# A change to a kernel

A Trainium2 kernel in Tile for eight cores. Each change is traced through the code before it is run; then its result is given, and at the end why.

## The inputs

From the reference program:

~~~python
kernel_name = 'mk_adj_resnorm_d2_adj_64_15752b'
def setup_float32(seed: int = 0):
    np.random.seed(seed)
    _w = jnp.asarray
    def _rec_inputs():
        import jax
        import jax.numpy as jnp
        _gk = jax.random.key(0)
        x = -0.0005207 + 1.001 * jax.random.normal(jax.random.fold_in(_gk, 1), (16, 1024, 64), jnp.float32)
        _w = (1.0 + jnp.arange(1024, dtype=jnp.float32)) ** -0.5
        _w = _w / _w.mean()
        _pij = jnp.clip(0.015625 * _w[:, None] * _w[None, :], 0.0, 1.0)
        _a = jax.random.uniform(jax.random.fold_in(_gk, 2), (1024, 1024)) < _pij
        _a = jnp.logical_or(_a, jnp.swapaxes(_a, -1, -2))
        _a = jnp.logical_or(_a, jnp.eye(1024, dtype=bool))
        _af = _a.astype(jnp.float32)
        _af = _af * jax.random.uniform(jax.random.fold_in(_gk, 3), (1024, 1024), jnp.float32, 0.05, 1)
        adj = _af
        return x, adj
    x, adj = _rec_inputs()
    def _L0_gnn_setup():
        import jax, jax.numpy as jnp
        import numpy as np
        B, N, C_IN, C_OUT = (16, 2048, 64, 64)
        key = jax.random.key(0)
        ks = jax.random.split(key, 7)
        scale = 1.0 / np.sqrt(C_IN)
        return {'x': jax.random.normal(ks[0], (B, N, C_IN), dtype=jnp.float32), 'adj': jax.random.uniform(ks[1], (N, N), dtype=jnp.float32), 'Wq': jax.random.normal(ks[2], (C_OUT, C_IN), dtype=jnp.float32) * scale, 'bq': jax.random.normal(ks[3], (C_OUT,), dtype=jnp.float32) * scale, 'Wk': jax.random.normal(ks[4], (C_OUT, C_IN), dtype=jnp.float32) * scale, 'bk': jax.random.normal(ks[5], (C_OUT,), dtype=jnp.float32) * scale, 'Wv': jax.random.normal(ks[6], (C_OUT, C_IN), dtype=jnp.float32) * scale}
    _L0_gnn_all = _L0_gnn_setup()
    _L0_gnn_in = {k: v for k, v in _L0_gnn_all.items() if k in ('Wq', 'bq', 'Wk', 'bk', 'Wv', )}
    del _L0_gnn_all
    def _L1_gnn_setup():
        import jax, jax.numpy as jnp
        import numpy as np
        B, N, IN_SIZE, K, OUT = (32, 2048, 64, 2, 64)
        NUM_MATRICES = 2 * K + 1
        key = jax.random.key(0)
        k1, k2, k3, k4 = jax.random.split(key, 4)
        inputs_and_state = jax.random.normal(k1, (B, N, IN_SIZE), dtype=jnp.float32)
        support0 = jax.random.uniform(k2, (N, N), dtype=jnp.float32) / N
        support1 = jax.random.uniform(k3, (N, N), dtype=jnp.float32) / N
        fan_in, fan_out = (IN_SIZE * NUM_MATRICES, OUT)
        std = 1.414 * np.sqrt(2.0 / (fan_in + fan_out))
        weight = jax.random.normal(k4, (fan_in, fan_out), dtype=jnp.float32) * std
        bias = jnp.zeros((OUT,), dtype=jnp.float32)
        return {'inputs_and_state': inputs_and_state, 'support0': support0, 'support1': support1, 'weight': weight, 'bias': bias}
    _L1_gnn_all = _L1_gnn_setup()
    _L1_gnn_in = {k: v for k, v in _L1_gnn_all.items() if k in ('weight', 'bias', )}
    del _L1_gnn_all
    return {
        "x": x,
        "adj": adj,
        "L0_gnn_Wq": _L0_gnn_in["Wq"],
        "L0_gnn_bq": _L0_gnn_in["bq"],
        "L0_gnn_Wk": _L0_gnn_in["Wk"],
        "L0_gnn_bk": _L0_gnn_in["bk"],
        "L0_gnn_Wv": _L0_gnn_in["Wv"],
        "L1_gnn_weight": _L1_gnn_in["weight"],
        "L1_gnn_bias": _L1_gnn_in["bias"],
    }
def setup_inputs():
    return {k: jnp.asarray(v).astype(jnp.bfloat16) for k, v in setup_float32(0).items()}
~~~

## The kernel

This version passes the check below.

~~~python
from concourse import mybir
import concourse.bass as bass
from concourse.libnrt import CoreAddress, get_dma_mask_from_physical, logical_to_physical_core_id
from concourse.masks import make_identity
F32 = mybir.dt.float32
BF = mybir.dt.bfloat16
ACT = mybir.ActivationFunctionType
ALU = mybir.AluOpType
AX = mybir.AxisListType
GROUPS = (range(1, 4), range(4, 8))
def input_shard_spec():
    return {"x": (("core_a", "core_b", "hbm"), None, None)}
def kernel(tc, ins, outs):
    nc = tc.nc
    E = mybir.EngineType
    with (
        tc.tile_pool(name="const", bufs=1) as cp,
        tc.tile_pool(name="data", bufs=1) as dp,
        tc.tile_pool(name="small", bufs=2) as sp,
        tc.tile_pool(name="psM", bufs=1, space=bass.MemoryType.PSUM) as psM,
    ):
        adjT = [dp.tile([128, 8, 4, 128], BF, name=f"adjT{half}") for half in range(2)]
        every = [dp.tile([128, len(GROUPS[k % 2]), 256], BF, name=f"every{k}") for k in range(8)]
        with (
            tc.collective(replica_groups=[list(range(8))], shared_outs=[adjT[0][:], adjT[1][:], *(e[:] for e in every)], sems=11) as cc,
            tc.manual_schedule(engines={E.PE, E.DVE, E.Activation, E.Pool}),
        ):
            body(tc, ins, outs, cc, cp, dp, sp, psM, adjT, every)
def body(tc, ins, outs, cc, cp, dp, sp, psM, adjT, every):
    nc = tc.nc
    x, adj = ins["x"], ins["adj"]
    wq, wk, bk, wv = (ins["L0_gnn_" + k] for k in ("Wq", "Wk", "bk", "Wv"))
    w1, b1 = ins["L1_gnn_weight"], ins["L1_gnn_bias"]
    out = outs[0]
    ident = cp.tile([128, 128], BF, name="ident")
    make_identity(nc, ident[:])
    x_sb = dp.tile([128, 2, 8, 64], BF, name="x_sb")
    wqk = cp.tile([64, 3, 64], BF, name="wqk")
    bk_sb = cp.tile([64, 1], BF, name="bk_sb")
    w1_sb = cp.tile([128, 5, 64], BF, name="w1_sb")
    bias_bc = cp.tile([128, 64], BF, name="bias_bc")
    adj_sb = dp.tile([128, 1024], BF, name="adj_sb")
    xv = x.rearrange("b (p t) c -> p b t c", t=8)
    nc.sync.dma_start(out=x_sb[:, 0], in_=xv[:, 0])
    nc.scalar.dma_start(out=wqk[:, 0, :], in_=wq[:, :])
    nc.scalar.dma_start(out=wqk[:, 1, :], in_=wk[:, :])
    nc.scalar.dma_start(out=bk_sb[:, 0:1], in_=bk[:].rearrange("(p f) -> p f", f=1))
    pid = nc.sync.partition_id()
    nc.sync.dma_start(out=adj_sb[:], in_=adj.rearrange("(p t) m -> p t m", t=8)[:, bass.ds(pid, 1), :].rearrange("p t m -> p (t m)"))
    nc.sync.dma_start(out=x_sb[:, 1], in_=xv[:, 1])
    nc.sync.dma_start(out=wqk[:, 2, :], in_=wv[:, :])
    nc.scalar.preload_act_table_set("natural_log_exp_and_others")
    w1v = w1.rearrange("(k c) o -> c k o", c=64)
    nc.gpsimd.dma_start(out=w1_sb[0:64], in_=w1v)
    nc.gpsimd.dma_start(out=w1_sb[64:128], in_=w1v)
    nc.gpsimd.dma_start(out=bias_bc[:], in_=b1[:].rearrange("(f c) -> f c", f=1).broadcast_to([128, 64]))
    xz = [[dp.tile([128, 512], BF, name=f"xz{b}{h}") for h in range(2)] for b in range(2)]
    for b in range(2):
        for h in range(2):
            nc.gpsimd.memset(xz[b][h][64 - 64 * h : 128 - 64 * h, :], 0.0)
    warm = cp.tile([128, 512], BF, name="warm")
    nc.vector.memset(warm[:], 0.0)
    cen = cp.tile([128, 128], BF, name="cen")
    nc.vector.memset(cen[:], 0.0)
    nc.vector.memset(cen[0:64, 0:64], -1.0 / 64)
    nc.vector.memset(cen[64:128, 64:128], -1.0 / 64)
    ones2 = cp.tile([128, 128], BF, name="ones2")
    nc.vector.memset(ones2[:], 0.0)
    nc.vector.memset(ones2[0:64, 0:64], 1.0 / 64)
    nc.vector.memset(ones2[64:128, 64:128], 1.0 / 64)
    onesblk = cp.tile([128, 2], BF, name="onesblk")
    nc.vector.memset(onesblk[:], 0.0)
    nc.vector.memset(onesblk[0:64, 0:1], 1.0 / 64)
    nc.vector.memset(onesblk[64:128, 1:2], 1.0 / 64)
    eps = cp.tile([128, 1], F32, name="eps")
    nc.vector.memset(eps[:], 1e-5)
    wvblk = cp.tile([128, 128], BF, name="wvblk")
    nc.vector.memset(wvblk[:], 0.0)
    w3blk = cp.tile([128, 3, 128], BF, name="w3blk")
    nc.vector.memset(w3blk[:], 0.0)
    nc.vector.tensor_add(cen[:], cen[:], ident[:])
    at = cp.tile([128, 128], BF, name="at")
    dvec = cp.tile([128, 1], F32, name="dvec")
    xt = [dp.tile([128, 512], BF, name=f"xt{b}") for b in range(2)]
    gt = [dp.tile([128, 1024], BF, name=f"gt{b}") for b in range(2)]
    v_sb = dp.tile([128, 8, 2, 64], BF, name="v_sb")
    negm = cp.tile([128, 16], F32, name="negm")
    ssum = cp.tile([128, 16], F32, name="ssum")
    rsum = cp.tile([128, 16], F32, name="rsum")
    Ex = dp.tile([128, 16, 1024], BF, name="Ex")
    us = dp.tile([128, 16, 64], BF, name="us")
    u_sb = dp.tile([128, 2, 8, 64], F32, name="u_sb")
    slot = dp.tile([128, 2, 512], BF, name="slot")
    P = {}
    def bank(tag, dtype=F32, shape=(128, 512)):
        return psM.tile(list(shape), dtype, name=tag)
    def transpose_x(b, pst):
        P["xt"] = pst
        for i in range(4):
            nc.tensor.transpose(pst[:, i, :], x_sb[:, b, 2 * i : 2 * i + 2, :].rearrange("p h c -> p (h c)"), ident[:])
    def xt_out(b):
        nc.vector.tensor_copy(xt[b][:], P["xt"][:].rearrange("a t p -> a (t p)"))
        for h in range(2):
            nc.gpsimd.tensor_copy(xz[b][h][64 * h : 64 * h + 64, :], xt[b][64 * h : 64 * h + 64, :])
    def g_mm(b, h, psg):
        P["g", h] = psg
        nc.tensor.matmul(psg[:], lhsT=at[64 * h : 64 * h + 64, :], rhs=xt[b][64 * h : 64 * h + 64, :], start=True, stop=True)
    def g_out_act(b, h, lo, hi):
        nc.scalar.activation(gt[b][:, 512 * h + lo : 512 * h + hi], P["g", h][:, lo:hi], ACT.Identity, bias=dvec[:, 0:1])
    def g_out_dve(b, h, lo, hi):
        nc.vector.tensor_scalar(gt[b][:, 512 * h + lo : 512 * h + hi], P["g", h][:, lo:hi], dvec[:, 0:1], None, op0=ALU.add)
    def v_mm(b, tag):
        psv = P["v"] = bank(tag)
        for i in range(4):
            nc.tensor.matmul(psv[:, 128 * i : 128 * i + 128], lhsT=xt[b][:, 128 * i : 128 * i + 128], rhs=wvblk[:], start=True, stop=True, skip_group_check=True)
    def v_out(b):
        nc.scalar.copy(v_sb[:, :, b], P["v"][:].rearrange("p (t c) -> p t c", c=64))
    S = {}
    def heat(ps, n):
        nc.tensor.matmul(ps[:, 0:n], lhsT=warm[:, 0:128], rhs=warm[:, 0:n], start=True, stop=True)
    def s_mm(k, hot=0):
        b, t = divmod(k, 8)
        S[k] = ps = psS.tile([128, 1024], F32, name="S")
        col = 512 * (t % 2) + 128 * (t // 2)
        if hot:
            heat(ps, hot)
        for h in range(2):
            hs = slice(64 * h, 64 * h + 64) if k < 2 else slice(0, 128)
            nc.tensor.matmul(ps[:, 512 * h : 512 * h + 512], lhsT=gt[b][hs, col : col + 128], rhs=xz[b][h][:] if k > 1 else xt[b][hs, :], start=True, stop=True)
    def s_max(k):
        nc.vector.tensor_reduce(negm[:, k : k + 1], S[k][:], axis=AX.X, op=ALU.max, negate=True)
    def s_exp(k):
        nc.scalar.activation(Ex[:, k, :], S[k][:], ACT.Exp, bias=negm[:, k : k + 1], accum_out=ssum[:, k : k + 1])
    with tc.tile_pool(name="ps0", bufs=1, space=bass.MemoryType.PSUM) as ps0:
        t0 = [ps0.tile([128, 4, 128], BF, name="b0"), *(ps0.tile([128, 512], F32, name=f"b{k}") for k in range(1, 6))]
        for _ in range(5):
            heat(t0[3], 512)
        transpose_x(0, t0[0])
        xt_out(0)
        psw = t0[1]
        heat(t0[3], 256)
        for h in range(2):
            hs = slice(64 * h, 64 * h + 64)
            nc.tensor.matmul(psw[hs, 0:128], lhsT=wqk[:, 1], rhs=wqk[:, 0].unsqueeze(1).broadcast_to([64, 2, 64]), start=True, stop=True, skip_group_check=True)
        nc.vector.tensor_copy(at[:], psw[:, 0:128])
        heat(t0[3], 512)
        g_mm(0, 0, t0[4])
        g_mm(0, 1, t0[5])
        for h in range(2):
            hs = slice(64 * h, 64 * h + 64)
            nc.tensor.matmul(psw[hs, 192:193], lhsT=wqk[:, 0], rhs=bk_sb[:], start=True, stop=True, skip_group_check=True)
        nc.vector.tensor_copy(dvec[:], psw[:, 192:193])
        g_out_dve(0, 0, 0, 256)
        g_out_act(0, 1, 0, 256)
        g_out_dve(0, 0, 256, 512)
        def adj_block(half):
            pt = bank(("mm", "acc")[half], BF, (128, 4, 128))
            for t in range(4):
                nc.tensor.transpose(pt[:, t, :], adj_sb[:, 4 * half + t :: 8], ident[:])
            nc.scalar.copy(slot[:, half], pt[:].rearrange("m t n -> m (t n)"))
            if half == 0:
                g_out_act(0, 1, 256, 512)
            inc = cc.remote_dma_broadcast_einops(adjT[half][:].rearrange("m r t n -> m r (t n)"), slot[:, half], remote_sem=cc.sems[half], local_sem=cc.sems[10], repeat="R p f -> S p R f")
            cc.wait_inc(cc.sems[half], inc, acquire=[adjT[half][:]])
        adj_block(0)
        for h in range(2):
            hs = slice(64 * h, 64 * h + 64)
            nc.tensor.matmul(t0[2][hs, 0:64], lhsT=wqk[:, 2], rhs=cen[0:64, 0:64], start=True, stop=True, skip_group_check=True)
        for h in range(2):
            hs = slice(64 * h, 64 * h + 64)
            nc.scalar.copy(wvblk[hs, hs], t0[2][hs, 0:64])
    psS_cm = tc.tile_pool(name="psS", bufs=3, space=bass.MemoryType.PSUM, reuse_waits="tile")
    psS = psS_cm.__enter__()
    s_mm(0)
    s_max(0)
    adj_block(1)
    s_mm(1, 512)
    s_exp(0)
    transpose_x(1, bank("mm", BF, (128, 4, 128)))
    s_mm(2, 512)
    w3 = cp.tile([128, 4, 64], F32, name="w3")
    bias_c = cp.tile([128, 64], BF, name="bias_c")
    def w3_prep():
        w24 = cp.tile([128, 64], F32, name="w24")
        nc.gpsimd.tensor_add(w24[:], w1_sb[:, 2], w1_sb[:, 4])
        nc.gpsimd.tensor_add(w3[:, 0], w24[:], w24[:])
        nc.gpsimd.tensor_add(w3[:, 1], w1_sb[:, 1], w1_sb[:, 3])
        nc.gpsimd.tensor_sub(w3[:, 2], w1_sb[:, 0], w24[:])
        for h in range(2):
            hs = slice(64 * h, 64 * h + 64)
            nc.gpsimd.tensor_add(w3[hs, 2], w3[hs, 2], ident[hs, hs])
        nc.gpsimd.tensor_copy(w3[:, 3], bias_bc[:])
        fold = cp.tile([128, 4, 32], F32, name="fold")
        nc.gpsimd.tensor_add(fold[:], w3[:, :, 0:32], w3[:, :, 32:64])
        for n in (16, 8, 4, 2, 1):
            nc.gpsimd.tensor_add(fold[:, :, 0:n], fold[:, :, 0:n], fold[:, :, n : 2 * n])
        w3m = cp.tile([128, 4], F32, name="w3m")
        nc.gpsimd.tensor_scalar(w3m[:], fold[:, :, 0], 1.0 / 64, None, op0=ALU.mult)
        for k in range(3):
            for h in range(2):
                hs = slice(64 * h, 64 * h + 64)
                nc.gpsimd.tensor_scalar(w3blk[hs, k, hs], w3[hs, k], w3m[hs, k : k + 1], None, op0=ALU.subtract)
        nc.gpsimd.tensor_scalar(bias_c[:], w3[:, 3], w3m[:, 3:4], None, op0=ALU.subtract)
    ob = [dp.tile([128, 8, 64], BF, name=f"o{b}") for b in range(2)]
    biasb = bias_c[:].unsqueeze(1).broadcast_to([128, 8, 64])
    biasb4 = bias_c[:].unsqueeze(1).broadcast_to([128, 4, 64])
    def w3_mm(dst, lhs, k, start):
        for i in range(4):
            nc.tensor.matmul(dst[:, 128 * i : 128 * i + 128], lhsT=lhs[:, 128 * i : 128 * i + 128], rhs=w3blk[:, k], start=start and i == 0, stop=False, skip_group_check=True)
    def a_blk(tn, tm):
        return adjT[tm // 4][:, tn, tm % 4, :]
    def u_mm(b, half, tag, tns=range(8)):
        if half == 0 and tag:
            P["u", b] = bank(tag)
        for tn in tns:
            for tm in range(4 * half, 4 * half + 4):
                nc.tensor.matmul(P["u", b][:, 64 * tn : 64 * tn + 64], lhsT=a_blk(tn, tm), rhs=v_sb[:, tm, b], start=tn == tns[0] and tm == 0, stop=tm == 7, skip_group_check=True)
    def u_out(b, lo=0, hi=8):
        nc.scalar.copy(u_sb[:, b, lo:hi].rearrange("p t c -> p (t c)"), P["u", b][:, 64 * lo : 64 * hi])
    def recip(lo, hi):
        nc.vector.reciprocal(rsum[:, lo:hi], ssum[:, lo:hi])
    def us_pool(k):
        nc.gpsimd.tensor_scalar(us[:, k], u_sb[:, k // 8, k % 8], rsum[:, k : k + 1], None, op0=ALU.mult)
    def hop(dst, rhs, tms, tns, start):
        for k, tn in enumerate(tns):
            for tm in tms:
                nc.tensor.matmul(dst[:, 64 * k : 64 * k + 64], lhsT=a_blk(tn, tm), rhs=rhs[:, tm], start=start and k == 0 and tm == 0, stop=tm == 7, skip_group_check=True)
    def ln2(b, pv, lo, hi):
        n = hi - lo
        sq2 = sp.tile([128, n, 64], F32, name=f"sq2_{n}")
        ss = sp.tile([128, n], F32, name=f"ss_{n}")
        l2 = sp.tile([128, n], F32, name=f"l2_{n}")
        rs2 = sp.tile([128, n], F32, name=f"rs2_{n}")
        pv = pv.rearrange("p (t c) -> p t c", c=64)
        nc.scalar.activation(sq2[:], pv, ACT.Square)
        yield
        nc.vector.tensor_reduce(ss[:], sq2[:], axis=AX.X, op=ALU.add)
        nc.scalar.activation(l2[:], ss[:], ACT.Ln, bias=eps[:, 0:1], scale=1.0 / 64)
        nc.scalar.activation(rs2[:], l2[:], ACT.Exp, scale=-0.5)
        yield
        nc.vector.tensor_tensor(ob[b][:, lo:hi], pv, rs2[:].unsqueeze(2).broadcast_to([128, n, 64]), op=ALU.mult)
        send(b, lo, hi)
        yield
    ov = out.rearrange("(r b) (p t) c -> b p r (t c)", b=2, t=8)
    def send(b, lo, hi):
        piece = 2 * (2 * b + lo // 4)
        for arm in tc.SwitchCoreId(engines=[mybir.EngineType.Pool], n=128):
            base, rank = arm.logical - arm.logical % 8, arm.logical % 8
            phys = [logical_to_physical_core_id(base + r) for r in range(8)]
            masks = [get_dma_mask_from_physical(phys[r], phys[0]) for r in range(8)]
            to = CoreAddress.from_physical(phys[0])
            for k, ranks in enumerate(GROUPS):
                land, sem = every[piece + k], cc.sems[2 + piece + k]
                if rank in ranks:
                    cc.remote_dma(land[:, rank - ranks[0]], ob[b][:, lo:hi].rearrange("p t c -> p (t c)"), remote_sem=sem, pid=to.pnc, routing_id=to.rid, dma_engine_mask=masks[rank])
                elif rank == 0:
                    cc.wait_inc(sem, sum(masks[r].bit_count() for r in ranks), acquire=[land[:]])
    sq0 = dp.tile([128, 512], BF, name="sq0")
    yc0 = dp.tile([128, 512], BF, name="yc0")
    yn0 = dp.tile([128, 512], BF, name="yn0")
    lnv = dp.tile([128, 2, 8], F32, name="lnv")
    rstd = dp.tile([128, 2, 8], F32, name="rstd")
    zr = dp.tile([128, 2, 8, 64], F32, name="zr")
    z2 = dp.tile([128, 2, 8, 64], BF, name="z2")
    z1 = dp.tile([128, 2, 8, 64], F32, name="z1")
    zs = dp.tile([128, 2, 8, 64], F32, name="zs")
    z0 = dp.tile([128, 2, 8, 64], BF, name="z0")
    a1 = dp.tile([128, 2, 8, 64], BF, name="a1")
    def grp(ap):
        return ap.rearrange("p (t c) -> p t c", c=64)
    def av_nat(dst, ks, first, last):
        for k in ks:
            for t in range(8):
                lo = 512 * (t % 2) + 128 * (t // 2)
                nc.tensor.matmul(dst[:, 64 * t : 64 * t + 64], lhsT=Ex[:, k, lo : lo + 128], rhs=us[:, k], start=k == first and t == 0, stop=k == last, skip_group_check=True)
    def av0_nat(lo, hi, last):
        if lo == 0:
            P["nat0"] = bank("mm")
        av_nat(P["nat0"], range(lo, hi), 0, last)
    def yn0_out():
        nc.scalar.copy(yn0[:], P["nat0"][:])
    def av0_t(lo, hi):
        for k in range(lo, hi):
            for h in range(2):
                nc.tensor.matmul(P["acc0"][64 * h : 64 * h + 64, :], lhsT=us[:, k], rhs=Ex[:, k, 512 * h : 512 * h + 512], start=False, stop=k == 7, skip_group_check=True)
    def cen0():
        P["acc0"] = bank("acc")
        nc.tensor.matmul(P["acc0"][:], lhsT=cen[:], rhs=xt[0][:], start=True, stop=False, skip_group_check=True)
    def tr0():
        for i in range(4):
            nc.tensor.matmul(P["acc0"][:, 128 * i : 128 * i + 128], lhsT=yn0[:, 128 * i : 128 * i + 128], rhs=ident[:], start=False, stop=False, skip_group_check=True)
    def yc0_out():
        nc.vector.tensor_copy(yc0[:], P["acc0"][:])
    def sq0_out():
        nc.scalar.activation(sq0[:], P["acc0"][:], ACT.Square)
    def psv0_mm():
        P["psv0"] = bank("acc")
        for i in range(4):
            nc.tensor.matmul(P["psv0"][:, 2 * i : 2 * i + 2], lhsT=sq0[:, 128 * i : 128 * i + 128], rhs=onesblk[:], start=True, stop=True, skip_group_check=True)
    def pz0_mm(k):
        P["pz", k] = bank(("mm", "acc", "acc")[k])
        w3_mm(P["pz", k], yc0, k, True)
    def rstd_act(b, ps):
        nc.scalar.activation(lnv[:, b], ps[:, 0:8], ACT.Ln, bias=eps[:, 0:1])
        nc.scalar.activation(rstd[:, b], lnv[:, b], ACT.Exp, scale=-0.5)
    def z_out(b, dst, src, lo, hi):
        nc.vector.tensor_tensor(dst[:, b, lo:hi], grp(src[:])[:, lo:hi], rstd[:, b, lo:hi].unsqueeze(2).broadcast_to([128, hi - lo, 64]), op=ALU.mult)
    def z0_pool(dst, k):
        nc.scalar.copy(zr[:, k - 1].rearrange("p t c -> p (t c)"), P["pz", k][:])
        nc.gpsimd.tensor_tensor(dst[:, 0] if k == 1 else zr[:, 1], zr[:, k - 1], rstd[:, 0].unsqueeze(2).broadcast_to([128, 8, 64]), op=ALU.mult)
        if k == 2:
            nc.gpsimd.tensor_tensor(dst[:, 0], zr[:, 1], biasb, op=ALU.add)
    def hop1_0(tns):
        if tns[0] == 0:
            P["pa0"] = bank("mm")
        hop(P["pa0"][:, 64 * tns[0] : 64 * tns[-1] + 64], z2[:, 0], range(8), tns, tns[0] == 0)
    def a0_out():
        nc.vector.tensor_tensor(a1[:, 0], grp(P["pa0"][:]), z1[:, 0], op=ALU.add)
    def y0_mm(g, tns, first=False, last=False):
        if first:
            P["y0", g] = bank(("mm", "acc")[g])
        for tn in tns:
            hop(P["y0", g][:, 64 * tn - 256 * g : 64 * tn - 256 * g + 64], a1[:, 0], range(8), [tn], tn % 4 == 0)
        if last:
            nc.tensor.matmul(P["y0", g][:, 0:256], lhsT=ident[:], rhs=z0[:, 0, 4 * g : 4 * g + 4], start=False, stop=True, skip_group_check=True)
    def nop():
        pass
    def us_pools(lo, hi):
        for k in range(lo, hi):
            us_pool(k)
    def us_dve(k):
        nc.vector.tensor_scalar(us[:, k], u_sb[:, k // 8, k % 8], rsum[:, k : k + 1], None, op0=ALU.mult)
    lo4, hi4 = range(4), range(4, 8)
    fill = [
        (lambda: v_mm(0, "acc"), lambda: v_out(0), lambda: xt_out(1), nop),
        (lambda: (g_mm(1, 0, bank("mm")), g_mm(1, 1, bank("acc"))), lambda: g_out_act(1, 1, 0, 512), lambda: g_out_dve(1, 0, 0, 512), nop),
        (lambda: (u_mm(0, 0, "mm"), v_mm(1, "acc")), nop, nop, nop),
        (lambda: u_mm(0, 1, "mm"), lambda: v_out(1), nop, nop),
        (lambda: u_mm(1, 0, "acc", lo4), lambda: u_out(0), lambda: (recip(0, 4), us_pools(0, 4)), nop),
        (lambda: (u_mm(1, 1, "acc", lo4), av0_nat(0, 2, 4)), nop, lambda: (recip(4, 5), us_pools(4, 5), w3_prep()), nop),
        (lambda: av0_nat(2, 5, 4), lambda: u_out(1, 0, 4), lambda: (recip(5, 6), us_dve(5)), nop),
        (lambda: (cen0(), av0_t(5, 6)), yn0_out, lambda: (recip(6, 8), us_dve(6), us_dve(7)), nop),
        (lambda: (tr0(), av0_t(6, 8), s_mm(10)), nop, yc0_out, nop),
        (
            lambda: (u_mm(1, 0, "mm", hi4), u_mm(1, 1, None, hi4)),
            lambda: (sq0_out(), u_out(1, 4, 8), psv0_mm(), pz0_mm(0), rstd_act(0, P["psv0"])),
            nop,
            nop,
        ),
        (lambda: pz0_mm(1), nop, lambda: (z_out(0, z2, P["pz", 0], 0, 8), recip(8, 10), us_pools(8, 10)), nop),
        (lambda: hop1_0(range(0, 2)), lambda: z0_pool(z1, 1), lambda: (recip(10, 11), us_pools(10, 11)), nop),
        (lambda: hop1_0(range(2, 5)), nop, lambda: (recip(11, 12), us_pools(11, 12)), nop),
        (lambda: hop1_0(range(5, 8)), nop, lambda: (recip(12, 13), us_pools(12, 13)), nop),
        (nop, nop, lambda: (recip(13, 14), us_dve(13)), nop),
        (nop, nop, nop, nop),
    ]
    HOT = {}
    for k in range(16):
        pe, act0, dve, act1 = fill[k]
        pe()
        act0()
        if k + 3 < 16 and k + 3 != 10:
            s_mm(k + 3, HOT.get(k + 3, 0))
        if k + 1 < 16:
            s_max(k + 1)
        dve()
        if k + 1 < 16:
            s_exp(k + 1)
        act1()
    psS_cm.__exit__(None, None, None)
    with tc.tile_pool(name="psT", bufs=1, space=bass.MemoryType.PSUM, reuse_waits="tile") as psT:
        T = [psT.tile([128, 512], F32, name=f"t{k}") for k in range(6)]
        nat, acc1 = T[4], [T[2], T[3]]
        psv, pz2, pz1, pz0 = T[4], T[0], T[1], T[5]
        pa = acc1
        py = [T[1], T[5], T[4], T[0]]
        def av1(k):
            for q in range(2):
                for h in range(2):
                    nc.tensor.matmul(acc1[q][64 * h : 64 * h + 64, 0:256], lhsT=us[:, k], rhs=Ex[:, k, 512 * h + 256 * q : 512 * h + 256 * q + 256], start=False, stop=k == 15, skip_group_check=True)
        yn = dp.tile([128, 512], BF, name="yn")
        av_nat(nat, range(8, 14), 8, 13)
        for q in range(2):
            nc.tensor.matmul(acc1[q][:, 0:256], lhsT=cen[:], rhs=xt[1][:, 256 * q : 256 * q + 256], start=True, stop=False, skip_group_check=True)
        pz0_mm(2)
        recip(14, 15)
        us_dve(14)
        a0_out()
        av1(14)
        nc.scalar.copy(yn[:], nat[:])
        z0_pool(z0, 2)
        cc.wait_inc(cc.sems[10], 2 * nc.gpsimd.remote_dma_broadcast_local_sem_inc, acquire_for_writing=[slot[:]], block_collective=True)
        recip(15, 16)
        us_dve(15)
        for q in range(2):
            for i in range(2):
                nc.tensor.matmul(acc1[q][:, 128 * i : 128 * i + 128], lhsT=yn[:, 256 * q + 128 * i : 256 * q + 128 * i + 128], rhs=ident[:], start=False, stop=False, skip_group_check=True)
        av1(15)
        y0_mm(0, range(0, 3), first=True)
        yc = dp.tile([128, 2, 256], BF, name="yc")
        sq = dp.tile([128, 2, 256], BF, name="sq")
        for q in range(2):
            nc.vector.tensor_copy(yc[:, 1 - q], acc1[1 - q][:, 0:256])
            nc.scalar.activation(sq[:, q], acc1[q][:, 0:256], ACT.Square)
        for i in range(4):
            nc.tensor.matmul(psv[:, 2 * i : 2 * i + 2], lhsT=sq[:, i // 2, 128 * (i % 2) : 128 * (i % 2) + 128], rhs=onesblk[:], start=True, stop=True, skip_group_check=True)
        ycf = yc[:].rearrange("p q n -> p (q n)")
        w3_mm(pz2, ycf, 0, True)
        rstd_act(1, psv)
        y0_mm(0, range(3, 4))
        w3_mm(pz1, ycf, 1, True)
        w3_mm(pz0, ycf, 2, True)
        y0_mm(0, (), last=True)
        l0 = [ln2(0, P["y0", 0][:, 0:256], 0, 4)]
        z_out(1, z2, pz2, 0, 4)
        z_out(1, z2, pz2, 4, 8)
        next(l0[0])
        y0_mm(1, hi4, first=True, last=True)
        l0.append(ln2(0, P["y0", 1][:, 0:256], 4, 8))
        hop(pa[0], z2[:, 1], lo4, lo4, True)
        hop(pa[1], z2[:, 1], lo4, hi4, True)
        next(l0[0])
        z_out(1, z1, pz1, 0, 8)
        hop(pa[0], z2[:, 1], hi4, lo4, False)
        next(l0[0])
        z_out(1, zs, pz0, 0, 8)
        nc.gpsimd.tensor_tensor(z0[:, 1], zs[:, 1], biasb, op=ALU.add)
        next(l0[1])
        next(l0[1])
        def a1_out(g):
            nc.vector.tensor_tensor(a1[:, 1, 4 * g : 4 * g + 4], grp(pa[g][:, 0:256]), z1[:, 1, 4 * g : 4 * g + 4], op=ALU.add)
        a1_out(0)
        hop(pa[1], z2[:, 1], hi4, hi4, False)
        a1_out(1)
        next(l0[1])
        def y1_mm(g, tms, first=False, last=False):
            hop(py[g], a1[:, 1], tms, range(2 * g, 2 * g + 2), first)
            if last:
                nc.tensor.matmul(py[g][:, 0:128], lhsT=ident[:], rhs=z0[:, 1, 2 * g : 2 * g + 2], start=False, stop=True, skip_group_check=True)
        def ln2_pair(lo, split):
            pd, pa_ = py[lo // 2], py[lo // 2 + 1]
            ss = sp.tile([128, 4], F32, name="ss_p")
            l2 = sp.tile([128, 4], F32, name="l2_p")
            rs2 = sp.tile([128, 4], F32, name="rs2_p")
            sqa = sp.tile([128, 2, 64], F32, name="sqa")
            sqd = sp.tile([128, 2, 64], F32, name="sqd")
            nc.scalar.activation(sqd[:], grp(pd[:, 0:128]), ACT.Square)
            for j in range(2):
                nc.scalar.activation(sqa[:, j], pa_[:, 64 * j : 64 * j + 64], ACT.Square, accum_out=ss[:, 2 + j : 3 + j])
            yield
            nc.vector.tensor_reduce(ss[:, 0:2], sqd[:], axis=AX.X, op=ALU.add)
            nc.scalar.activation(l2[:], ss[:], ACT.Ln, bias=eps[:, 0:1], scale=1.0 / 64)
            nc.scalar.activation(rs2[:], l2[:], ACT.Exp, scale=-0.5)
            yield
            for j, ps in ((0, pd), (2, pa_))[0 : 1 if split else 2]:
                nc.vector.tensor_tensor(ob[1][:, lo + j : lo + j + 2], grp(ps[:, 0:128]), rs2[:, j : j + 2].unsqueeze(2).broadcast_to([128, 2, 64]), op=ALU.mult)
            for j in (2, 3) if split else ():
                nc.scalar.activation(ob[1][:, lo + j], pa_[:, 64 * j - 128 : 64 * j - 64], ACT.Copy, scale=rs2[:, j : j + 1])
            send(1, lo, lo + 4)
            yield
        for tms, first in ((lo4, True), (hi4, False)):
            for g in range(2):
                y1_mm(g, tms, first, not first)
        l1 = [ln2_pair(0, False), ln2_pair(4, True)]
        next(l1[0])
        next(l1[0])
        for g in range(2, 4):
            y1_mm(g, range(8), True, True)
        next(l1[0])
        next(l1[1])
        next(l1[1])
        next(l1[1])
    for arm in tc.SwitchCoreId(engines=[mybir.EngineType.SP], n=128):
        if arm.logical % 8 == 0:
            for piece in range(4):
                b, lo = divmod(4 * piece, 8)
                cols = slice(64 * lo, 64 * lo + 256)
                nc.sync.dma_start(out=ov[b][:, 0:1, cols], in_=ob[b][:, lo : lo + 4].rearrange("p t c -> p (t c)").unsqueeze(1))
                for k, ranks in enumerate(GROUPS):
                    nc.sync.dma_start(out=ov[b][:, ranks[0] : ranks[-1] + 1, cols], in_=every[2 * piece + k][:])
~~~

## The check

Each version is built for the chip and then run in the instruction-level simulator with its race detector on. The run must end, and the outputs must be finite and agree with the reference within bounds. A version can fail by a data race, a semaphore race, a deadlock, NaN or inf, wrong values, a read of memory that it has not written, or a refusal by the build. The simulator fills memory that was never written with NaN and refuses most reads of bytes that still belong to an earlier tile. Tile gives a tile its slot at its first write; tiles of one tag take their slots in the order in which the code first writes them, while other ready work may be reordered; a deadlock over slots is found when the kernel is built.

## Change 1, to the kernel above

~~~diff
--- before.py
+++ after.py
@@ -180,6 +180,7 @@
     s_mm(2, 512)
     w3 = cp.tile([128, 4, 64], F32, name="w3")
     bias_c = cp.tile([128, 64], BF, name="bias_c")
+    w3m = cp.tile([128, 4], F32, name="w3m")
     def w3_prep():
         w24 = cp.tile([128, 64], F32, name="w24")
         nc.gpsimd.tensor_add(w24[:], w1_sb[:, 2], w1_sb[:, 4])
@@ -194,8 +195,8 @@
         nc.gpsimd.tensor_add(fold[:], w3[:, :, 0:32], w3[:, :, 32:64])
         for n in (16, 8, 4, 2, 1):
             nc.gpsimd.tensor_add(fold[:, :, 0:n], fold[:, :, 0:n], fold[:, :, n : 2 * n])
-        w3m = cp.tile([128, 4], F32, name="w3m")
         nc.gpsimd.tensor_scalar(w3m[:], fold[:, :, 0], 1.0 / 64, None, op0=ALU.mult)
+    def w3_centre():
         for k in range(3):
             for h in range(2):
                 hs = slice(64 * h, 64 * h + 64)
@@ -333,24 +334,24 @@
     lo4, hi4 = range(4), range(4, 8)
     fill = [
         (lambda: v_mm(0, "acc"), lambda: v_out(0), lambda: xt_out(1), nop),
-        (lambda: (g_mm(1, 0, bank("mm")), g_mm(1, 1, bank("acc"))), lambda: g_out_act(1, 1, 0, 512), lambda: g_out_dve(1, 0, 0, 512), nop),
+        (lambda: (g_mm(1, 0, bank("mm")), g_mm(1, 1, bank("acc"))), lambda: g_out_act(1, 1, 0, 512), lambda: (g_out_dve(1, 0, 0, 512), w3_prep()), nop),
         (lambda: (u_mm(0, 0, "mm"), v_mm(1, "acc")), nop, nop, nop),
         (lambda: u_mm(0, 1, "mm"), lambda: v_out(1), nop, nop),
         (lambda: u_mm(1, 0, "acc", lo4), lambda: u_out(0), lambda: (recip(0, 4), us_pools(0, 4)), nop),
-        (lambda: (u_mm(1, 1, "acc", lo4), av0_nat(0, 2, 4)), nop, lambda: (recip(4, 5), us_pools(4, 5), w3_prep()), nop),
+        (lambda: (u_mm(1, 1, "acc", lo4), av0_nat(0, 2, 4)), nop, lambda: (recip(4, 5), us_pools(4, 5), w3_centre()), nop),
         (lambda: av0_nat(2, 5, 4), lambda: u_out(1, 0, 4), lambda: (recip(5, 6), us_dve(5)), nop),
-        (lambda: (cen0(), av0_t(5, 6)), yn0_out, lambda: (recip(6, 8), us_dve(6), us_dve(7)), nop),
-        (lambda: (tr0(), av0_t(6, 8), s_mm(10)), nop, yc0_out, nop),
+        (lambda: (cen0(), av0_t(5, 6)), yn0_out, lambda: (recip(6, 7), us_dve(6)), nop),
+        (lambda: (tr0(), av0_t(6, 7)), nop, lambda: (recip(7, 8), us_dve(7), av0_t(7, 8), s_mm(11)), nop),
+        (lambda: u_mm(1, 0, "mm", hi4), lambda: (sq0_out(), psv0_mm(), u_mm(1, 1, None, hi4)), yc0_out, nop),
         (
-            lambda: (u_mm(1, 0, "mm", hi4), u_mm(1, 1, None, hi4)),
-            lambda: (sq0_out(), u_out(1, 4, 8), psv0_mm(), pz0_mm(0), rstd_act(0, P["psv0"])),
             nop,
+            lambda: (u_out(1, 4, 8), pz0_mm(0), rstd_act(0, P["psv0"]), pz0_mm(1)),
+            lambda: (recip(8, 10), us_pools(8, 10)),
             nop,
         ),
-        (lambda: pz0_mm(1), nop, lambda: (z_out(0, z2, P["pz", 0], 0, 8), recip(8, 10), us_pools(8, 10)), nop),
-        (lambda: hop1_0(range(0, 2)), lambda: z0_pool(z1, 1), lambda: (recip(10, 11), us_pools(10, 11)), nop),
-        (lambda: hop1_0(range(2, 5)), nop, lambda: (recip(11, 12), us_pools(11, 12)), nop),
-        (lambda: hop1_0(range(5, 8)), nop, lambda: (recip(12, 13), us_pools(12, 13)), nop),
+        (nop, nop, lambda: (z_out(0, z2, P["pz", 0], 0, 8), recip(10, 11), us_pools(10, 11)), nop),
+        (lambda: hop1_0(range(0, 3)), lambda: z0_pool(z1, 1), lambda: (recip(11, 12), us_pools(11, 12)), nop),
+        (lambda: hop1_0(range(3, 8)), nop, lambda: (recip(12, 13), us_pools(12, 13)), nop),
         (nop, nop, lambda: (recip(13, 14), us_dve(13)), nop),
         (nop, nop, nop, nop),
     ]
@@ -359,7 +360,7 @@
         pe, act0, dve, act1 = fill[k]
         pe()
         act0()
-        if k + 3 < 16 and k + 3 != 10:
+        if k + 3 < 16 and k + 3 != 11:
             s_mm(k + 3, HOT.get(k + 3, 0))
         if k + 1 < 16:
             s_max(k + 1)
~~~

### Trace

1. The hunks, in order.
- Hunk 1: `w3m` (`cp`, [128,4] F32) is now created outside `w3_prep`.
- Hunk 2: `w3_prep` ends after the `w3m` write. The rest becomes `w3_centre`, which writes `w3blk` and `bias_c`.
- Hunk 3: in the `fill` table, `w3_prep` moves to trip 1 and `w3_centre` to trip 5. `recip(6, 8)` is split over trips 7 and 8. `av0_t(7, 8)` and `s_mm(11)` move into the dve place of trip 8. `yc0_out` moves to trip 9, after `psv0_mm`. `u_out(1,4,8)`, `pz0_mm(0)`, `rstd_act` and `pz0_mm(1)` move to trip 10, `z_out` for `z2` to trip 11, and the `hop1_0` calls to trips 12 and 13 with ranges 0-2 and 3-7. Touched, among others: tags "mm", "acc", "S", and `us`, `rsum`, `u_sb`, `yc0`, `z2`.
- Hunk 4: the skipped S index becomes 11 instead of 10.

2. `w3m`, `w3_prep`, `w3_centre`. Are all names and bytes in place? `w3m` has one `tile()` call before both functions, is written by `nc.gpsimd.tensor_scalar(w3m[:], fold[:, :, 0], ...)` at trip 1 and read by `w3_centre` at trip 5. `w3` and `bias_c` are outer names too. `w24` and `fold` stay local to `w3_prep`, and `w3_centre` uses neither. `w3blk` is zeroed by VectorE long before, and its first matmul reader is `pz0_mm(0)` at trip 10. `biasb` is first read in `z0_pool(z0, 2)` after the loop. `w1_sb`, `bias_bc` and `ident` are filled near the top. Every operand is SBUF, as Pool needs. Pool at trip 1 waits only for work that stands earlier in the code, so nothing later blocks it. Closed.

3. S tiles, three slots. `s_mm(j)` needs the slot of S[j-3], last read by `s_exp(j-3)`.
- Trip 0 writes S[3], and `s_exp(0)` came before the loop.
- Trip 7: 10 != 11, so S[10] is written. It needs `s_exp(7)`, issued in trip 6.
- Trip 8: the generic call is skipped. `s_mm(11)` runs in the dve place and needs `s_exp(8)` from trip 7.
- Trip 9: S[12] needs `s_exp(9)` from trip 8. Trip 12: S[15] needs `s_exp(12)` from trip 11.
Each index from 3 to 15 appears once, in rising order. `s_max(10)` in trip 9 finds S[10] from trip 7, and `s_max(11)` in trip 10 finds S[11] from trip 8. Closed.

4. `us` for batch 0. Is `us[:, 7]` written before `av0_t(7, 8)`? Trip 8's dve place reads `recip(7, 8), us_dve(7), av0_t(7, 8), s_mm(11)`, in that order. `ssum[:, 7]` comes from `s_exp(7)` in trip 6, and `us[:, 6]` is written in trip 7 before `av0_t(6, 7)` in trip 8. PE waits for `us_dve(7)`; DVE stands behind `s_max(9)`, which needs S[9] from trip 6. No cycle. The group in acc0 is `cen0` (start, all 512 columns), av 5, `tr0`, av 6, av 7 with stop at k == 7. One start covers the bank, so every later matmul accumulates, which matches the Trainium skill's PSUM page on accumulation groups.

5. Tag "acc" at trip 9, the delicate place. The code order is `sq0_out()` (ACT reads acc0), `psv0_mm()` (`P["psv0"] = bank("acc")`, PE writes), `u_mm(1, 1, None, hi4)`, then `s_mm(12)`, `s_max(10)`, `yc0_out` (DVE reads acc0). So psv0's first write stands in the code before the last reader of acc0, with one slot. Does `yc0_out` read psv0's bytes? No: `yc0_out` uses `P["acc0"]`, which still names the old tile; psv0 is under its own key. The slot passes at first write, once the earlier tile is released, and the release depends on all of that tile's accessors, including the later-coded `yc0_out`.

6. Does that wait close a cycle under per-engine order?
- PE: av0_t(7), `s_mm(11)`, `u_mm(1,0,hi4)`, then psv0's matmul, waiting for `sq0_out` and `yc0_out`; after it `u_mm(1,1)` and `s_mm(12)`.
- DVE: `us_dve(7)`, `s_max(10)`, `yc0_out`. `s_max(10)` needs S[10], ahead of psv0 on PE. `yc0_out` needs acc0 complete, that is av0_t(7), also ahead.
- ACT: `s_exp(9)`, `sq0_out`, `s_exp(10)`. `sq0_out` needs acc0 and `s_max(9)`.
- Pool plays no part.
Neither reader depends on psv0 or anything behind it on PE. The two readers share one bank; same-bank pairs of two engines are serialized, here ACT then DVE, with no edge back. There is no cycle, unless the builder processes all engines strictly in one code order, which the given rule that other ready work may be reordered speaks against. The printed lines hold no earlier instance of this shape, so some uncertainty remains.

7. Tag "mm" from trip 7. nat0 is last read by `yn0_out` in trip 7. u(1) is taken in trip 9, with start at tn = 4, tm = 0, and completed by `u_mm(1, 1, None, hi4)` after psv0 in another bank. `u_out(1, 4, 8)` reads it in trip 10, then `pz0_mm(0)` takes "mm". `z_out` reads it in trip 11, `hop1_0(range(0, 3))` takes "mm" in trip 12, `a0_out` reads it after the loop, and only then does `y0_mm(0, ..., first=True)` take the tag. Each tile's last reader is coded before the next first write.

8. Tag "acc" from trip 9. psv0 is read by the Ln in `rstd_act(0, P["psv0"])` in trip 10, and `pz0_mm(1)` follows it in the same tuple. PE waits for that ACT instruction; ACT stands behind `s_exp(10)` and `u_out`, both fed by earlier PE work. pz1 is read by the copy in `z0_pool(z1, 1)` in trip 12, and `pz0_mm(2)` comes after the loop. Closed.

9. Reads that moved. `pz0_mm(0)` reads `yc0` (trip 9) and `w3blk` (trip 5). `z_out` reads `rstd[:, 0]` from trip 10. `hop1_0` reads `z2[:, 0]` from trip 11. `z0_pool(z1, 1)` follows `pz0_mm(1)`, and its Pool operands `zr` and `rstd` are SBUF. Closed by writers that precede in code.

10. `hop1_0` ranges. First call: columns 0:192, start true, so k == 0, tm == 0 clears the bank's bits. Second call: `tns[0] == 3`, columns 192:512, start false; those columns have clear bits, so each first matmul overwrites and later ones add. Both calls cover tn 0 to 7 once. Closed.

11. `us` for batch 1. `recip(8, 10)` in trip 10 needs `s_exp(9)` from trip 8. `recip(10, 11)` in trip 11 needs `s_exp(10)` from trip 9; 11 in trip 12 and 12 in trip 13 follow the same distance. `us_pool(12)` reads `u_sb[:, 1, 4]`, written in trip 10; `us_pool(8)` to `us_pool(11)` read blocks 0 to 3 from trip 6. `av_nat(nat, range(8, 14), ...)` after the loop finds 8 to 13 written. No gap.

12. Weighing. Arithmetic and shapes are unchanged, and semaphores are untouched. The riskiest access is psv0's first write to the single "acc" slot, coded ahead of `yc0_out`. It closes because DVE's path to `yc0_out` needs nothing on PE past `s_mm(10)` and av0_t(7), both ahead of psv0's write. The residual risk is a slot deadlock at build if the builder treats late reads more strictly. The forecast is a pass.

Verdict before the run: it passes the check (chance of passing: 77 in 100).

### Result

The version passed the check.

## Why change 1 passed

A near version read memory that it had not written, or went out of bounds:

~~~text
concourse.bass_interp.WorkerFailure: Worker process crashed during simulation: 1 (exit code 1), 2 (exit code 1), 3 (exit code 1), 4 (exit code 1), 5 (exit code 1), 6 (exit code 1), 7 (exit code 1), 8 (exit code 1)
Worker 1 raised RuntimeError: Attempt to read data for sbuf tensor us_185 (id: 45) accessed memory that's uninitialized
(The other workers' errors are in this exception's `raised`, and on stderr.)
~~~

From that version to this one:

~~~diff
--- before.py
+++ after.py
@@ -342,5 +342,5 @@
         (lambda: av0_nat(2, 5, 4), lambda: u_out(1, 0, 4), lambda: (recip(5, 6), us_dve(5)), nop),
         (lambda: (cen0(), av0_t(5, 6)), yn0_out, lambda: (recip(6, 7), us_dve(6)), nop),
-        (lambda: (tr0(), av0_t(6, 8)), nop, lambda: (recip(7, 8), us_dve(7)), nop),
+        (lambda: (tr0(), av0_t(6, 7)), nop, lambda: (recip(7, 8), us_dve(7), av0_t(7, 8), s_mm(11)), nop),
         (lambda: u_mm(1, 0, "mm", hi4), lambda: (sq0_out(), psv0_mm(), u_mm(1, 1, None, hi4)), yc0_out, nop),
         (
@@ -361,5 +361,5 @@
         pe()
         act0()
-        if k + 3 < 16:
+        if k + 3 < 16 and k + 3 != 11:
             s_mm(k + 3, HOT.get(k + 3, 0))
         if k + 1 < 16:
~~~

The place most likely to break was `us[:, 7]`. The change splits `recip(6, 8), us_dve(6), us_dve(7)`, so `us_dve(7)` is now issued in trip 8's dve place, while `pe()` of that trip runs first. The line that keeps it right is `(tr0(), av0_t(6, 7)), nop, lambda: (recip(7, 8), us_dve(7), av0_t(7, 8), s_mm(11))`: block 7's matmul reads `us[:, 7]` only after `us_dve(7)` in code order, so a dependency on that write exists.

The near version had `av0_t(6, 8)` in the `pe` place, ahead of `us_dve(7)`. Its reading `lhsT=us[:, k]` at k = 7 then had no earlier writer to wait for, and the run reported "sbuf tensor us_185 ... uninitialized". The message names the tensor, not the index; the lines that differ leave block 7 as the only one read early. The rule comes from the code and the message: a read takes its order from writes already issued.

The moved `s_mm(11)` goes with the altered test `k + 3 != 11`, which stops a second S[11] from being written in the same trip. S[11] is still taken after S[10] and before S[12], and `s_max(11)` comes in trip 10.

On a chip. No chip run of this version is shown, and a pass in the simulator leaves that open.

The trace in hindsight. The forecast was right. Step 4 decided it: it took up `us[:, 7]` and quoted the dve tuple in order, and step 3 closed the S sequence. One detail of step 1 is inexact: `pz0_mm(1)` was already in trip 10, so it only moves from that trip's `pe` place to its `act0` place; nothing later rests on this. The doubt left open in steps 6 and 12, a slot deadlock because psv0's first write on "acc" is coded ahead of `yc0_out`, is settled by the result: the build accepted it. Step 6 rested in part on how the builder orders ready work, and marked that as uncertain.

To carry over. When a software-pipelined table splits or delays a producer, check for each block index that the consuming matmul is still issued after its write, and that a hand-placed call is matched by the skip in the generic loop.
